# A change to a kernel

A Trainium2 kernel in raw Bass. Each change is traced through the code before it is run; then its result is given, and at the end why.

## The inputs

From the reference program:

~~~python
kernel_name = 'mk_adaln_attn_ffn_d1_seqx_r8_e214e0'
~~~

The reference program's inputs, by name, type and shape:

~~~text
x: float32 [8, 128, 512]
itok_B_0_7: int32 [8]
itok_B_0_23: int32 [8]
L0_cond_W: float32 [512, 512]
L0_cond_Wr: float32 [8, 512]
L0_cond_A: float32 [8, 16, 512]
L0_cond_B: float32 [8, 512, 16]
L0_attn_up_w: float32 [128, 512]
L0_attn_gate_w: float32 [128, 512]
L0_attn_local_point: float32 [128]
L0_attn_local_approx_output: float32 [512, 128]
L0_attn_fuse_weight: float32 [512, 128, 6]
L0_attn_discount_factor: float32 [6]
L0_attn_ffn_gate_w: float32 [1248, 512]
L0_attn_ffn_up_w: float32 [1248, 512]
L0_attn_ffn_down_w: float32 [512, 1248]
L0_cond2_W: float32 [512, 512]
L0_cond2_b: float32 [512]
L0_cond2_lora_As: float32 [32, 512, 16]
L0_cond2_lora_Bs: float32 [32, 16, 512]
L0_ffn_w1: float32 [1376, 512]
L0_ffn_w3: float32 [1376, 512]
L0_ffn_w2: float32 [512, 1376]
L0_ffn_lora_A1: float32 [16, 512]
L0_ffn_lora_B1: float32 [1376, 16]
L0_ffn_lora_A3: float32 [16, 512]
L0_ffn_lora_B3: float32 [1376, 16]
L0_ffn_lora_A2: float32 [16, 1376]
L0_ffn_lora_B2: float32 [512, 16]
~~~

## The kernel

This version passes the check below. Parts that the changes do not touch are left out, as marked.

~~~python
from contextlib import ExitStack
import concourse.bass as bass
from concourse import mybir
ALU = mybir.AluOpType
ACT = mybir.ActivationFunctionType
AX = mybir.AxisListType
F32 = mybir.dt.float32
F32R = mybir.dt.float32r
I32 = mybir.dt.int32
BF16 = mybir.dt.bfloat16
P = 128
BATCH, SEQ, D = 8, 128, 512
TOKENS = BATCH * SEQ
HALVES = 2
N = TOKENS // HALVES
TILES = N // P
KC = D // P
EXPERTS, RANK = 8, 16
SLOTS = 32
ORDERS = 6
THD = 2.5
F1, F2 = 1248, 1376
C1, C2 = -(-F1 // P), -(-F2 // P)
SCALING = 2.0
LANG_BIAS = 5.0
BIG = 3.0e38
P_CW = 0
P_CA = P_CW + KC
P_CB = P_CA + 1
P_UP = P_CB + 1
P_GATE = P_UP + 1
P_AP = P_GATE + 1
P_FFN = P_AP + 1 + ORDERS
RING = 4
WARM = 34
KS = 96
LO_A = slice(64, 96)
LO_B = slice(32, 64)
SU_LOADS = 6
S2_B = 3 * D
KB = TILES * RANK
TOP, BOTTOM = slice(0, KB), slice(KB, 2 * KB)
S_WR = 0
S_LP = S_WR + KC * EXPERTS
S_B2 = S_LP + 1
S_DISC = S_B2 + KC
S_REV = S_DISC + ORDERS
S_IOTA = S_REV + EXPERTS
S_MASK = S_IOTA + EXPERTS
S_ID = S_MASK + TILES
S_IDS = S_ID + P
S_COLS = S_IDS + BATCH
FIRST = [("x", 0, 0), ("w", 0, 0), ("x", 0, 1), ("x", 0, 2), ("w", 0, 1), ("x", 0, 3), ("x", 1, 0), ("x", 1, 1), ("w", 0, 2),
         ("x", 1, 2), ("x", 1, 3), ("w", 0, 3)]
OUTPUTS = [(0, 0, slice(0, N), 2), (1, 0, slice(0, N), 3), (0, 1, slice(0, N), 0), (1, 1, slice(0, N), 1),
           (0, 2, slice(0, N), 7), (0, 3, slice(0, N), 6), (1, 2, slice(0, N), 5), (1, 3, slice(0, N // 2), 4),
           (1, 3, slice(N // 2, N), 2)]
BLOCKS = [(s,) + b for s in range(2)
          for b in [("u", 0), ("u", 1), ("u", 2), ("u", 3), ("u", 4), ("d", 0), ("d", 1),
                    ("u", 5), ("u", 6), ("u", 7), ("u", 8), ("d", 2), ("d", 3), ("u", 9)] + [("u", 10), ("e", 0)] * s]
F2 = 14
LAST, END = F2 - 1, len(BLOCKS) - 1
CHUNKS = (C1, 11)
TAIL = (8, 10)
POS = {(s, c): q for q, (s, kind, c) in enumerate(BLOCKS) if kind == "u"}
SLOT = [p % RING for p in range(P_FFN)]
P_ONE, P_TWO, BLOCK_PIECES = {}, {}, []
for _q in range(F2):
    for _n in range(2):
        (P_ONE, P_TWO)[_n][_q] = len(SLOT)
        BLOCK_PIECES.append((_n, _q))
        SLOT.append(((0, 1), (3, 2))[_q % 2][_n])
P_S13 = len(SLOT)
P_S2 = P_S13 + 1
P_TAIL = P_S2 + 4
P_W2 = P_TAIL + 2
SLOT += [0, 1, 4, 5, 3, 2, 0, 1, 4, 5, 3]
for _q in range(F2, len(BLOCKS)):
    P_ONE[_q], P_TWO[_q] = len(SLOT), len(SLOT) + 1
    SLOT += ((0, 1), (3, 2))[_q % 2]
P_END = len(SLOT)
SLOT.append(0)
PIECES = len(SLOT)
PLANE = 7 * 256
PART1 = (slice(0, 256), slice(1536, 1792))
PART2 = (slice(256, 1792), slice(0, 1536))
RAW1 = (slice(0, 256), slice(3840, 4096))
RAW2 = (slice(512, 2048), slice(2048, 3584))
RAWS = {"A11": (0, 3840), "A21": (256, 3584), "A12": (512, 3328), "A22": (768, 3072)}
SUM_AT = (1024, 2048)
SUMS = {"S1": 0, "S3": 256, "S4": 512, "S2": 768}
OPERAND = {"A11": (0, 1536), "A12": (256, 1280), "A22": (512, 1024),
           "S1": (768, 0), "S3": (1024, 256), "S4": (1280, 512), "S2": (1536, 768)}
B11, B21, B22, T1, T2, T3, T4 = range(7)
B12 = T4
G_SUM, G_SPLIT = {}, {}
_sums = _splits = 0
for _s in range(2):
    for _c in range(0, TAIL[_s], 2):
        for _k, _names in ((0, ("T1",)), (1, ("T2", "T3")), (1, ("T4",))):
            _sums += 1
            for _name in _names:
                G_SUM[_s, _c + _k, _name] = _sums
        for _k, _names in ((0, ("T1",)), (1, ("T2", "T3")), (1, ("B21", "B22")), (1, ("T4",))):
            _splits += 1
            for _name in _names:
                G_SPLIT[_s, _c + _k, _name] = _splits
    for _c in range(TAIL[_s], CHUNKS[_s]):
        for _h in range(2):
            _splits += 1
            G_SPLIT[_s, _c, _h] = _splits
MERGE = {}
for _what in [("block", _q) for _q in range(F2, END + 1)] + [("piece", 0)]:
    MERGE[_what] = len(MERGE)
MERGED = {("block", F2): 1, ("block", F2 + 1): 2, ("piece", 0): 3}
SHORT_A, SHORT_B, SHORT_C, SHORT_E, SHORT_D = (2, 0), (3, 1), (7, 6), (4, 6), (5, 7)
SU_AT = {F2 + 1: 2, F2 + 5: 3, F2 + 7: 4, F2 + 11: 5}
BANK_A, BANK_B, BANK_C, BANK_E = ((2, 4), (0, 2)), ((3, 5), (1, 3)), (1, 5), (0, 4)
def x_count(h, c):
    return KC * h + c + 1
def build(nc, x, slot_ids, small, pieces, parts, lora_a, lora_b, stk_up, out):
    with ExitStack() as ctx:
        def sb(name, shape, dt=F32):
            return ctx.enter_context(nc.sbuf_tensor(name, shape, dt))
        def sem(name):
            return ctx.enter_context(nc.semaphore(name))
        AT = 16512
        SLOT_BYTES = 2 * N * 4
        HT_AT, G_AT = AT, AT + 14 * SLOT_BYTES
        sb("arena", [P, 28 * SLOT_BYTES // 4])
        delta = sb("delta", [P, 2 * N])
        DELTA_AT = AT + 28 * SLOT_BYTES
        HT = nc.alloc_sbuf_tensor_at("HT", [P, 7, 2, 2, N], F32R, offset=HT_AT)
        G = nc.alloc_sbuf_tensor_at("G", [P, 14, 2, N], F32R, offset=G_AT)
        HF = nc.alloc_sbuf_tensor_at("HF", [P, HALVES, KC, N], F32, offset=HT_AT + T2 * 2 * SLOT_BYTES)
        HF2 = [nc.alloc_sbuf_tensor_at(f"HF2{g}", [P, 2, N], F32, offset=G_AT + g * SLOT_BYTES) for g in (5, 7, 9, 8)]
        X = sb("X", [P, HALVES, KC, N])
        WU = sb("WU", [P, 2, 2, PLANE], F32R)
        DW = G[:, 12:14]
        raw = sb("raw", [P, 8, N])
        T = sb("T", [P, 8, N])
        ga_raw = nc.alloc_sbuf_tensor_at("ga_raw", [P, BATCH * KC * RANK], F32, offset=DELTA_AT)
        S13 = sb("S13", [KS, D], F32R)
        S2 = sb("S2", [KS, 4 * D], F32R)
        SU = sb("SU", [KS, 4 * P], F32R)
        su_raw = sb("su_raw", [KS, 4 * P])
        WR = sb("WR", [P, KC, 2, EXPERTS], F32R)
        sm = sb("sm", [P, S_COLS])
        idf = sb("idf", [P, BATCH])
        slot_i = sb("slot_i", [1, BATCH], I32)
        slot_f = sb("slot_f", [1, 3, BATCH])
        slot_ok = sb("slot_ok", [1, BATCH], I32)
        warm = sb("warm", [P, P], BF16)
        unused = sb("unused", [P, 1])
        coef = sb("coef", [P, ORDERS])
        at = DELTA_AT + 2048
        lang = nc.alloc_sbuf_tensor_at("lang", [P, BATCH, EXPERTS], F32, offset=at)
        lg = nc.alloc_sbuf_tensor_at("lg", [P, BATCH, EXPERTS], F32, offset=at + 256)
        lg2 = nc.alloc_sbuf_tensor_at("lg2", [P, BATCH, EXPERTS], F32, offset=at + 512)
        eq = nc.alloc_sbuf_tensor_at("eq", [P, 2, BATCH, EXPERTS], F32, offset=at + 768)
        one1 = nc.alloc_sbuf_tensor_at("one1", [P, BATCH, EXPERTS], F32, offset=at + 1280)
        one2 = nc.alloc_sbuf_tensor_at("one2", [P, BATCH, EXPERTS], F32, offset=at + 1536)
        col = nc.alloc_sbuf_tensor_at("col", [P, 8, BATCH], F32, offset=at + 1792)
        PS = ctx.enter_context(nc.psum_tensor("PS", [P, 8, N], F32))
        PB = [PS[:, i, :] for i in range(8)]
        raw_flat = raw[:].rearrange("p a n -> p (a n)")
        wu_flat = WU[:].rearrange("p a b n -> p (a b n)")
        def wu_at(k):
            return wu_flat[:, k:k + 2 * N].rearrange("p (b n) -> p b n", b=2)
        XS = [[HT[:, T2 + k // 2, k % 2] for k in range(KC)], [G[:, KC + k] for k in range(KC)]]
        CW = [G[:, k] for k in range(KC)]
        CA, CB, UPW, GATEW = G[:, 8], G[:, 9], DW[:, 0], DW[:, 1]
        GATED = [G[:, 10], G[:, 11]]
        APW = [wu_at(2 * N * m) for m in range(ORDERS + 1)]
        TERM = [[G[:, 2 * m + h] for m in range(ORDERS + 1)] for h in range(HALVES)]
        H = [[HT[:, (B11, B21)[c // 2], c % 2] for c in range(KC)], [HT[:, (B12, B22)[c // 2], c % 2] for c in range(KC)]]
        XS2 = [[HT[:, T1 + k // 2, k % 2] for k in range(KC)], [HT[:, T4, 0], HT[:, T4, 1], G[:, 10], G[:, 11]]]
        W2 = [G[:, 2 * k] for k in range(KC)]
        A2S = G[:, 8]
        B2S = DW
        MASKED = [G[:, 1], G[:, 3]]
        gb_raw = T[:, 6:8, :]
        LT = T[0:2 * EXPERTS, 6:8, :]
        HFQ = [{B11: HF[:, 0, 0:2], B21: HF[:, 0, 2:4], B12: HF[:, 1, 0:2], B22: HF[:, 1, 2:4]},
               {B11: HF2[0][:], B21: HF2[1][:], B12: HF2[2][:], B22: HF2[3][:]}]
        LOGITS, LOWB, GATEST = (0, 2), (1, 6), (2, 0)
        LOGITST = LOGITS[0]
        BASE1 = ((3, 7, 4, 5), (0, 1, 2, 3))
        UPB, GATEB = (4, 6), (5, 7)
        APB = ((0, 1, 2, 3), (4, 5, 6, 7))
        DOWNB = ((6, 7, 2, 4), (5, 0, 3, 1))
        LOW2B = (6, 7)
        BASE2 = ((2, 4, 5, 0), (1, 3, 5, 4))
        x_in = [[sem(f"x_in{h}{c}") for c in range(KC)] for h in range(HALVES)]
        small_in = sem("small_in")
        slots_in = sem("slots_in")
        raw_in = [sem(f"raw_in{s}") for s in range(RING + 2)]
        sum_in, sum_two = [sem("sum_in0"), sem("sum_in1")], [sem("sum_two0"), sem("sum_two1")]
        sums_in = sem("sums_in")
        lora_a_in, lora_b_in = sem("lora_a_in"), sem("lora_b_in")
        su_in = sem("su_in")
        out_done = sem("out_done")
        warm_ready = sem("warm_ready")
        logits_t_done = sem("logits_t_done")
        logits_done = sem("logits_done")
        low_done = sem("low_done")
        gates_t_done = sem("gates_t_done")
        base_done = sem("base_done")
        upgate_done = sem("upgate_done")
        order_done = sem("order_done")
        approx_done = sem("approx_done")
        p1_done, p2_done, p3_done, p4_done = sem("p1_done"), sem("p2_done"), sem("p3_done"), sem("p4_done")
        p5_done, p6_done, p7_done = sem("p5_done"), sem("p6_done"), sem("p7_done")
        down1_done, down2_done = sem("down1_done"), sem("down2_done")
        merge_done = sem("merge_done")
        hi_first = sem("hi_first")
        stacked_low = sem("stacked_low")
        hi_w = sem("hi_w")
        hi_x = sem("hi_x")
        hi_wr = sem("hi_wr")
        hi_low = sem("hi_low")
        hi_base = sem("hi_base")
        hi_quad = sem("hi_quad")
        hi_term = sem("hi_term")
        hi_t = sem("hi_t")
        hi_g = sem("hi_g")
        silu = [sem("silu0"), sem("silu1")]
        copied_ab, copied_bc, copied_e = sem("copied_ab"), sem("copied_bc"), sem("copied_e")
        hi_x1 = sem("hi_x1")
        hi_lora = sem("hi_lora")
        hi_su = sem("hi_su")
        coef_done = sem("coef_done")
        logits_copied = sem("logits_copied")
        exp_done = sem("exp_done")
        gates_copied = sem("gates_copied")
        abs_done = sem("abs_done")
        wr_ready = sem("wr_ready")
        lang_done = sem("lang_done")
        slots_ok = sem("slots_ok")
        first_ready = sem("first_ready")
        w_ready = sem("w_ready")
        x_ready = sem("x_ready")
        low_mul = sem("low_mul")
        low_ready = sem("low_ready")
        base_ready = sem("base_ready")
        logits_read = sem("logits_read")
        gap_done = sem("gap_done")
        gates_done = sem("gates_done")
        delta_done = sem("delta_done")
        term_mul = sem("term_mul")
        term_ready = sem("term_ready")
        res_added = sem("res_added")
        t_made = sem("t_made")
        t_ready = sem("t_ready")
        sums_done = sem("sums_done")
        added_b, added_d = sem("added_b"), sem("added_d")
        g_mul = [sem("g_mul0"), sem("g_mul1")]
        g_ready = sem("g_ready")
        g_summed = sem("g_summed")
        out_a, out_b, out_c, out_d = sem("out_a"), sem("out_b"), sem("out_c"), sem("out_d")
        x1_done = sem("x1_done")
        x1_ready = sem("x1_ready")
        lora_ready = sem("lora_ready")
        su_ready = sem("su_ready")
        merged = sem("merged")
        delta_out, merged_in = sem("delta_out"), sem("merged_in")
        out_ready = sem("out_ready")
        dve_step = sem("dve_step")
        def f32(ap):
            return ap.bitcast(F32)
        def raw_slot(p):
            k = (0, 1, 6, 7, 2, 3)[SLOT[p]]
            return raw[:, k, :]
        def raw_count(p):
            return 16 * SLOT[:p + 1].count(SLOT[p])
        def before_in_slot(p):
            return max([q for q in range(p) if SLOT[q] == SLOT[p]] or [P_TWO[LAST - 1]])
        def term_count(h, m):
            return 2 * (m - 1) + h + 1
        def split_count(h, m):
            return 2 * h + m + 1 if m < 2 else 2 * m + h + 1
        def a2_part(h, part):
            return A2S[:, h, :].rearrange("p (k a b r) -> p k a b r", k=KC, a=2, b=TILES)[:, :, part]
        def a2_raw(h):
            return (ga_raw[:, h * KC * KB:(h + 1) * KC * KB]
                    .rearrange("p (b k r) -> p k b r", k=KC, b=TILES))
        def base2(h, c):
            return KC * (HALVES + h) + c + 1
        def t_count(k):
            return 6 + 3 * k
        def unit(s, c):
            return C1 * s + c
        def side(q):
            return BLOCKS[q][0]
        def is_up(q):
            return BLOCKS[q][1] == "u"
        def number(q):
            return BLOCKS[q][2]
        def chunk_of(q):
            return side(q), number(q)
        def outputs(q):
            return 4 * side(q) + number(q) + 1
        def outputs_ab(q):
            return outputs(q) - side(q)
        def second_down(q):
            return not is_up(q) and not is_up(q - 1)
        def w_set(q):
            return (q + side(q)) % 2
        def sum_region(q):
            a = SUM_AT[q % 2]
            return raw_flat[:, a:a + 1024]
        def merge_region(q):
            a = 3072 * (q % 2)
            return raw_flat[:, a:a + 1024]
        def merged_by_dma(q):
            return q - F2 - 1
        def a_free(q):
            return (silu[0], unit(*chunk_of(q)) + 1) if is_up(q) else (out_a, outputs_ab(q))
        def b_free(q):
            return (silu[1], unit(*chunk_of(q)) + 1) if is_up(q) else (out_b, outputs_ab(q))
        def c_free(q):
            return (g_mul[0], unit(*chunk_of(q)) + 1) if is_up(q) else (out_c, outputs(q))
        def a_wait(q):
            return {0: (res_added, 3), 1: (res_added, 5), F2: (hi_base, base2(0, 3)),
                    F2 + 1: (hi_base, base2(0, 0))}.get(q) or a_free(q - 2)
        def b_wait(q):
            return {0: (res_added, 4), 1: (res_added, 6), F2: (hi_base, base2(1, 0)),
                    F2 + 1: (hi_base, base2(1, 1))}.get(q) or b_free(q - 2)
        def c_wait(q):
            return {0: (res_added, 2), F2: (hi_base, base2(1, 2))}.get(q) or c_free(q - 1)
        def e_wait(q):
            return {0: (res_added, 1), F2: (hi_base, base2(1, 3))}.get(q) or (copied_e, q)
        def bank_a(q):
            return PB[BANK_A[side(q)][q % 2]]
        def bank_b(q):
            return PB[BANK_B[side(q)][q % 2]]
        def bank_c(q):
            return PB[BANK_C[side(q)]]
        def bank_e(q):
            return PB[BANK_E[side(q)]]
        def g_op(s, c, op):
            return G[:, 2 * op + c // 2 % 2]
        def g_ops(s, c, op, step, part):
            a = 2 * op + c // 2 % 2
            return G[:, a:a + 2 * step + 1:2 * step, part, :]
        def tail_g(s, c, h):
            return G[:, ((1, 7), (3, 5))[c - TAIL[s]][h]]
        def tail_w(j):
            return wu_at(2 * N * j)
        def tail_w2():
            return G[:, 3]
        block = ctx.enter_context(nc.Block())
        @block.sync
        def _(sp):
            for kind, h, c in FIRST:
                if kind == "x":
                    sp.dma_start(X[:, h, c, :], x[h, c]).then_inc(x_in[h][c], 16)
                else:
                    sp.dma_start(raw_slot(P_CW + c), pieces[P_CW + c]).then_inc(raw_in[SLOT[P_CW + c]], 16)
            for p in range(RING, PIECES):
                k, q = BLOCK_PIECES[p - P_FFN] if P_FFN <= p < P_S13 else (None, None)
                if k == 1:
                    if q > 1:
                        sp.wait_ge(w_ready, P_TWO[q - 2] + 1)
                    sp.dma_start(sum_region(q), parts[q][:, 0:1024]).then_inc(sum_in[q % 2], 16)
                sp.wait_ge(w_ready, before_in_slot(p) + 1)
                if k == 0:
                    a11 = slice(256 * (q % 2), 256 * (q % 2) + 256)
                    sp.dma_start(raw_slot(p)[:, a11], pieces[p][:, a11]).then_inc(raw_in[SLOT[p]], 16)
                else:
                    sp.dma_start(raw_slot(p), pieces[p]).then_inc(raw_in[SLOT[p]], 16)
            for n, (h, c, cols, _) in enumerate(OUTPUTS):
                sp.wait_ge(out_ready, n + 1)
                sp.dma_start(out[h, c, :, cols], X[:, h, c, cols]).then_inc(out_done, 16)
            sp.wait_ge(out_done, 16 * len(OUTPUTS))
        @block.gpsimd
        def _(pool):
            pool.dma_start(sm[:], small).then_inc(small_in, 16)
            pool.dma_start(slot_i[:], slot_ids).then_inc(slots_in, 16)
            pool.wait_ge(slots_ok, 1)
            for b in range(BATCH):
                s = pool.value_load(slot_ok[0:1, b:b + 1], min_val=0, max_val=SLOTS - 1)
                pool.dma_start(ga_raw[:, b * KC * RANK:(b + 1) * KC * RANK], lora_a[s]).then_inc(lora_a_in, 16)
            pool.dma_start(su_raw[:], stk_up[0]).then_inc(su_in, 16)
            def sums_by_dma(q):
                k, n, at = q % 2, q // 2 + 1, SUM_AT[q % 2]
                pool.wait_ge(sum_in[k], 16 * n)
                pool.dma_start(raw_flat[:, at:at + 768], parts[q][:, 1024:1792], accum_op=ALU.add).then_inc(sum_two[k], 16)
            for q in range(F2):
                sums_by_dma(q)
            pool.wait_ge(g_ready, G_SPLIT[0, TAIL[0] - 1, "T4"])
            for b in range(BATCH):
                s = pool.value_load(slot_ok[0:1, b:b + 1], min_val=0, max_val=SLOTS - 1)
                for row in (b % TILES * RANK, KB + b % TILES * RANK):
                    pool.dma_start(gb_raw[row:row + RANK, b // TILES, :], lora_b[s]).then_inc(lora_b_in, 16)
            def su_load(q):
                pool.wait_ge(su_ready, q)
                pool.dma_start(su_raw[:], stk_up[q]).then_inc(su_in, 16)
            def merge_by_dma(q):
                for p in (P_ONE[q], P_TWO[q]):
                    pool.wait_ge(raw_in[SLOT[p]], raw_count(p))
                pool.wait_ge(delta_out, merged_by_dma(q))
                pool.dma_start(merge_region(q), delta[:], accum_op=ALU.add).then_inc(merged_in, 16)
            for q in range(1, 3):
                su_load(q)
            for q in range(F2 + 2, END + 1):
                if q in (F2 + 5, F2 + 9, F2 + 11):
                    su_load({F2 + 5: 3, F2 + 9: 4, F2 + 11: 5}[q])
                merge_by_dma(q)
        @block.scalar
        def _(act):
            def copy(o, i):
                return nc.scalar.activation(o, i, ACT.Copy)
            def x_hi(h, c):
                act.wait_ge(x_in[h][c], 16)
                copy(XS[h][c][:, 0, :], X[:, h, c, :]).then_inc(hi_x, 1)
            def w_hi(p, dst):
                act.wait_ge(raw_in[SLOT[p]], raw_count(p))
                copy(dst[:, 0, :], raw_slot(p)).then_inc(hi_w, 1)
            def gate_low(h):
                act.wait_ge(low_mul, h + 1)
                copy(GATED[h][:, 0, :], T[:, 2 + h, :]).then_inc(hi_low, 1)
            def base_hi(h, c):
                act.wait_ge(base_done, KC * h + c + 1)
                hi = copy(H[h][c][:, 0, :], PB[BASE1[h][c]][:])
                if h == 0:
                    hi = copy(HF[:, 0, c, :], PB[BASE1[h][c]][:])
                hi.then_inc(hi_base, 1)
            act.wait_ge(warm_ready, 1)
            nc.scalar.activation(unused[:], warm[:, 0:1], ACT.Exp)
            for kind, h, c in FIRST:
                if kind == "x":
                    x_hi(h, c)
                elif c:
                    w_hi(P_CW + c, CW[c])
                else:
                    act.wait_ge(raw_in[P_CW], raw_count(P_CW))
                    copy(CW[0][:, 0, 0:P], raw_slot(P_CW)[:, 0:P]).then_inc(hi_first, 1)
                    copy(CW[0][:, 0, P:], raw_slot(P_CW)[:, P:]).then_inc(hi_w, 1)
                    act.wait_ge(small_in, 16)
                    copy(WR[:, :, 0, :], sm[:, S_WR:S_WR + KC * EXPERTS].rearrange("p (k e) -> p k e", k=KC)).then_inc(hi_wr, 1)
            w_hi(P_CA, CA)
            w_hi(P_CB, CB)
            nc.scalar.activation(coef[:], sm[:, S_DISC:S_DISC + ORDERS], ACT.Exp, scale=-1.0).then_inc(coef_done, 1)
            for h in range(HALVES):
                act.wait_ge(logits_t_done, h + 1)
                copy(LT[:, h, :], PB[LOGITS[h]][0:2 * EXPERTS, :]).then_inc(logits_copied, 1)
            act.wait_ge(gap_done, 1)
            nc.scalar.activation(col[:, 5, :], col[:, 4, :], ACT.Exp).then_inc(exp_done, 1)
            for h in range(HALVES):
                act.wait_ge(gates_t_done, h + 1)
                copy(T[:, h, :], PB[GATEST[h]][:]).then_inc(gates_copied, 1)
            for h in range(HALVES):
                gate_low(h)
            for c in range(KC):
                base_hi(0, c)
# ... lines 457 to 483 left out
            def t_hi(op, src, made, count):
                act.wait_ge(t_made, made)
                copy(HT[:, op, :, 0, :], src).then_inc(hi_t, 1)
# ... lines 487 to 520 left out
            def s13_hi():
                act.wait_ge(raw_in[SLOT[P_S13]], raw_count(P_S13))
                copy(S13[:], raw_slot(P_S13)[0:KS]).then_inc(hi_w, 1)
            def s2_hi(k):
                act.wait_ge(raw_in[SLOT[P_S2 + k]], raw_count(P_S2 + k))
                copy(S2[:, k * D:(k + 1) * D], raw_slot(P_S2 + k)[0:KS]).then_inc(hi_w, 1)
            def copy_ab(q):
                act.wait_ge(*b_wait(q))
                act.wait_ge(p1_done, q + 1)
                copy(bank_b(q), bank_a(q)).then_inc(copied_ab, 1)
            def copy_bc(q):
                act.wait_ge(*c_wait(q))
                act.wait_ge(p6_done, q + 1)
                copy(bank_c(q), bank_b(q)).then_inc(copied_bc, 1)
# ... lines 535 to 539 left out
            def silu_of(n, h, bank):
                if n:
                    act.wait_ge(g_mul[h], n)
                nc.scalar.activation(T[:, h, :], bank, ACT.Silu).then_inc(silu[h], 1)
            def block_silu(q, h):
                if is_up(q):
                    act.wait_ge((p2_done, p3_done)[h], q + 1)
                    silu_of(unit(*chunk_of(q)), h, (bank_a, bank_b)[h](q))
            def tail_g_hi(s, c, h):
                act.wait_ge(g_mul[h], unit(s, c) + 1)
                copy(tail_g(s, c, h)[:, 0, :], T[:, 2 + h, :]).then_inc(hi_g, 1)
            def t1_hi(s, c):
                act.wait_ge(g_summed, G_SUM[s, c, "T1"])
                copy(g_ops(s, c, B11, T1, 0), T[:, 2:7:4, :]).then_inc(hi_g, 1)
            def t23_hi(s, c):
                act.wait_ge(g_summed, G_SUM[s, c, "T2"])
                copy(g_ops(s, c, T2, 1, 0), T[:, 6:8, :]).then_inc(hi_g, 1)
            def b2_hi(s, c):
                for h in range(HALVES):
                    act.wait_ge(g_mul[h], unit(s, c) + 1)
                copy(g_ops(s, c, B21, 1, 0), T[:, 2:4, :]).then_inc(hi_g, 1)
            def t4_hi(s, c):
                act.wait_ge(g_summed, G_SUM[s, c, "T4"])
                copy(g_op(s, c, T4)[:, 0, :], T[:, 2, :]).then_inc(hi_g, 1)
# ... lines 564 to 651 left out
            def x1_hi(h):
                for c in range(KC):
                    act.wait_ge(x1_done, KC * h + c + 1)
                    copy(XS2[h][c][:, 0, :], X[:, h, c, :]).then_inc(hi_x1, 1)
            act.wait_ge(lora_a_in, 16 * BATCH)
            for h in range(HALVES):
                copy(a2_part(h, 0), a2_raw(h)).then_inc(hi_lora, 1)
            x1_hi(0)
            x1_hi(1)
            act.wait_ge(lora_b_in, 2 * 16 * BATCH)
            copy(B2S[:, :, 0, :], gb_raw).then_inc(hi_lora, 1)
            copy(B2S[TOP, :, 1, :], gb_raw[TOP]).then_inc(hi_lora, 1)
            su_hi(0)
            def low_hi(h):
                act.wait_ge(low_mul, HALVES + h + 1)
                copy(MASKED[h][:, 0, :], T[:, h, :]).then_inc(hi_low, 1)
                copy(MASKED[h][BOTTOM, 1, :], T[TOP, h, :]).then_inc(stacked_low, 1)
            def base2_out(h, c):
                act.wait_ge(base_done, base2(h, c))
                nc.scalar.activation(HFQ[1][((B11, B21), (B12, B22))[h][c // 2]][:, c % 2, :], PB[BASE2[h][c]][:], ACT.Identity,
                                     bias=sm[:, S_B2 + c:S_B2 + c + 1]).then_inc(hi_base, 1)
            def quad_hi(op, n):
                act.wait_ge(hi_base, n)
                copy(HT[:, op, :, 0, :], HFQ[1][op]).then_inc(hi_quad, 1)
            def quad_half_hi(op, k, n):
                act.wait_ge(hi_base, n)
                copy(HT[:, op, k, 0, :], HFQ[1][op][:, k, :]).then_inc(hi_quad, 1)
            def t_half_hi(op, k, src, n):
                act.wait_ge(t_made, n)
                copy(HT[:, op, k, 0, :], src).then_inc(hi_t, 1)
# ... lines 682 to 717 left out
        def _(dve):
            steps = [0]
            def step(ins):
                steps[0] += 1
                ins.then_inc(dve_step, 1)
                dve.wait_ge(dve_step, steps[0])
            V = nc.vector
            def lo(dst, full, hi):
                return V.tensor_tensor(dst, full, f32(hi), ALU.subtract)
            def x_lo(h, c):
                dve.wait_ge(hi_x, KC * h + c + 1)
                lo(XS[h][c][:, 1, :], X[:, h, c, :], XS[h][c][:, 0, :]).then_inc(x_ready, 1)
            def w_lo(p, dst):
                dve.wait_ge(hi_w, p + 1)
                lo(dst[:, 1, :], raw_slot(p), dst[:, 0, :]).then_inc(w_ready, 1)
            def small_col(a, n=1):
                return sm[:, a:a + n]
            full = [P, BATCH, EXPERTS]
            def over_e(ap):
                return ap.unsqueeze(2).to_broadcast(full)
# ... lines 738 to 744 left out
            def route():
                dve.wait_ge(logits_done, 1)
                ps = PB[LOGITST][:, 0:BATCH * 2 * EXPERTS].rearrange("p (t a e) -> p t a e", t=BATCH, a=2)
                step(V.scalar_tensor_tensor(lg2[:], lang[:], LANG_BIAS, ps[:, :, 0, :], ALU.mult, ALU.add))
                V.tensor_tensor(lg[:], ps[:, :, 1, :], lg2[:], ALU.add).then_inc(logits_read, 1)
# ... lines 750 to 754 left out
            def gates():
# ... lines 756 to 762 left out
                for h in range(HALVES):
                    own = one1[:, TILES * h:TILES * (h + 1), :].rearrange("p t e -> p (t e)").unsqueeze(2)
                    V.tensor_copy(T[:, 4 + h, :].rearrange("p (a r) -> p a r", r=RANK),
                                  own.to_broadcast([P, TILES * EXPERTS, RANK])).then_inc(gates_done, 1)
            def gate_low(h):
                dve.wait_ge(low_done, h + 1)
# ... lines 769 to 772 left out
            def base_lo(h, c):
                dve.wait_ge(hi_base, KC * h + c + 1)
                lo(H[h][c][:, 1, :], PB[BASE1[h][c]][:], H[h][c][:, 0, :]).then_inc(base_ready, 1)
            V.memset(warm[:], 0.0).then_inc(warm_ready, 1)
            for kind, h, c in FIRST:
# ... lines 778 to 781 left out
                else:
# ... lines 783 to 786 left out
                    dve.wait_ge(hi_wr, 1)
                    lo(WR[:, :, 1, :], sm[:, S_WR:S_WR + KC * EXPERTS].rearrange("p (k e) -> p k e", k=KC),
                       WR[:, :, 0, :]).then_inc(wr_ready, 1)
            dve.wait_ge(small_in, 16)
            step(V.tensor_copy(idf[:], small_col(S_IDS, BATCH).bitcast(I32)))
            V.tensor_tensor(lang[:], sm[:, S_IOTA:S_IOTA + EXPERTS].unsqueeze(1).to_broadcast([P, BATCH, EXPERTS]),
                            idf[:].unsqueeze(2).to_broadcast([P, BATCH, EXPERTS]), ALU.is_equal).then_inc(lang_done, 1)
            dve.wait_ge(lang_done, 1)
            w_lo(P_CA, CA)
# ... lines 796 to 826 left out
            def term_lo(h, m):
                dve.wait_ge(hi_term, split_count(h, m))
                src = T[:, 4 + 2 * h + m % 2, :] if m else PB[UPB[h]][:]
                lo(TERM[h][m][:, 1, :], src, TERM[h][m][:, 0, :]).then_inc(term_ready, 1)
# ... lines 831 to 850 left out
            def t_add(dst, a, b):
                V.tensor_tensor(dst, a, b, ALU.subtract).then_inc(t_made, 1)
            def t_neg(dst, a, b):
                V.scalar_tensor_tensor(dst, a, -1.0, b, ALU.mult, ALU.subtract).then_inc(t_made, 1)
            def t_lo(op, src, n):
                dve.wait_ge(hi_t, n)
                lo(HT[:, op, :, 1, :], src, HT[:, op, :, 0, :]).then_inc(t_ready, 1)
            def part1_lo(q):
                dve.wait_ge(hi_w, P_ONE[q] + 1)
                k, w = q % 2, WU[:, w_set(q)]
                lo(w[:, 1, PART1[k]], raw_flat[:, RAW1[k]], w[:, 0, PART1[k]]).then_inc(w_ready, 1)
            def part2_lo(q):
                dve.wait_ge(hi_w, P_TWO[q] + 1)
                k, w = q % 2, WU[:, w_set(q)]
                lo(w[:, 1, PART2[k]], raw_flat[:, RAW2[k]], w[:, 0, PART2[k]]).then_inc(w_ready, 1)
            def raws(q, name):
                a = RAWS[name][q % 2]
                return raw_flat[:, a:a + 256]
            def sum_at(q, name):
                a = SUM_AT[q % 2] + SUMS[name]
                return raw_flat[:, a:a + 256]
# ... lines 872 to 892 left out
            def tail_lo(j):
                w_lo(P_TAIL + j, tail_w(j))
            def add_b(q):
                dve.wait_ge(copied_bc, q + 1)
                dve.wait_ge(copied_e, q + 1)
                V.tensor_tensor(bank_b(q), bank_b(q), T[:, 4, :], ALU.add).then_inc(added_b, 1)
            def add_d(q):
                dve.wait_ge(p7_done, q + 1)
                V.tensor_tensor(T[:, 5, :], bank_c(q), T[:, 4, :], ALU.add).then_inc(added_d, 1)
            def g_home(s, c, h):
                return T[:, 7 if h and c < TAIL[s] and c % 2 == 0 else 2 + h, :]
# ... lines 904 to 916 left out
            def t1_sum(s, c):
                dve.wait_ge(g_mul[0], unit(s, c) + 1)
                dve.wait_ge(g_mul[1], unit(s, c) + 1)
                V.tensor_tensor(T[:, 6, :], T[:, 2, :], T[:, 7, :], ALU.subtract).then_inc(g_summed, 1)
# ... lines 921 to 925 left out
            def t4_sum(s, c):
                dve.wait_ge(g_ready, G_SPLIT[s, c, "B21"])
                V.scalar_tensor_tensor(T[:, 2, :], T[:, 6, :], -1.0, T[:, 2, :], ALU.mult, ALU.subtract).then_inc(g_summed, 1)
            def tail_g_lo(s, c, h):
                dve.wait_ge(hi_g, G_SPLIT[s, c, h])
                lo(tail_g(s, c, h)[:, 1, :], T[:, 2 + h, :], tail_g(s, c, h)[:, 0, :]).then_inc(g_ready, 1)
            def t1_lo(s, c):
                dve.wait_ge(hi_g, G_SPLIT[s, c, "T1"])
                lo(g_ops(s, c, B11, T1, 1), T[:, 2:7:4, :], g_ops(s, c, B11, T1, 0)).then_inc(g_ready, 1)
            def t23_lo(s, c):
                dve.wait_ge(hi_g, G_SPLIT[s, c, "T2"])
                lo(g_ops(s, c, T2, 1, 1), T[:, 6:8, :], g_ops(s, c, T2, 1, 0)).then_inc(g_ready, 1)
            def b2_lo(s, c):
                dve.wait_ge(hi_g, G_SPLIT[s, c, "B21"])
                lo(g_ops(s, c, B21, 1, 1), T[:, 2:4, :], g_ops(s, c, B21, 1, 0)).then_inc(g_ready, 1)
            def t4_lo(s, c):
                dve.wait_ge(hi_g, G_SPLIT[s, c, "T4"])
                lo(g_op(s, c, T4)[:, 1, :], T[:, 2, :], g_op(s, c, T4)[:, 0, :]).then_inc(g_ready, 1)
# ... lines 944 to 1021 left out
            def s13_lo():
                dve.wait_ge(hi_w, P_S13 + 1)
                V.tensor_tensor(S13[LO_A], raw_slot(P_S13)[LO_A], f32(S13[LO_A]), ALU.subtract).then_inc(w_ready, 1)
            def s2_lo(k):
                dve.wait_ge(hi_w, P_S2 + k + 1)
                rows, cols = LO_A if k < 3 else LO_B, slice(k * D, (k + 1) * D)
                V.tensor_tensor(S2[rows, cols], raw_slot(P_S2 + k)[rows], f32(S2[rows, cols]), ALU.subtract).then_inc(w_ready, 1)
            def su_lo(q):
                dve.wait_ge(hi_su, q + 1)
                V.tensor_tensor(SU[LO_B], su_raw[LO_B], f32(SU[LO_B]), ALU.subtract).then_inc(su_ready, 1)
# ... lines 1032 to 1045 left out
            def short_add_b(e):
                dve.wait_ge(copied_bc, END + e + 1)
                dve.wait_ge(copied_e, END + e + 1)
                V.tensor_tensor(PB[SHORT_B[e]], PB[SHORT_B[e]], T[:, SHORT_E[e], :], ALU.add).then_inc(added_b, 1)
            def short_add_d(e):
                dve.wait_ge(p7_done, END + e + 1)
                V.tensor_tensor(T[:, SHORT_D[e], :], PB[SHORT_C[e]], T[:, SHORT_E[e], :], ALU.add).then_inc(added_d, 1)
            def short_out_d(e):
                V.tensor_tensor(X[:, 1, 2 + e, :], X[:, 1, 2 + e, :], T[:, SHORT_D[e], :], ALU.subtract).then_inc(out_d, 1)
# ... lines 1055 to 1087 left out
            def x1_add(h, c):
                dve.wait_ge(down1_done, KC * h + c + 1)
                V.tensor_tensor(X[:, h, c, :], PB[DOWNB[h][c]][:], X[:, h, c, :], ALU.add).then_inc(x1_done, 1)
            def x1_lo(h, c):
                dve.wait_ge(hi_x1, KC * h + c + 1)
                lo(XS2[h][c][:, 1, :], X[:, h, c, :], XS2[h][c][:, 0, :]).then_inc(x1_ready, 1)
# ... lines 1094 to 1107 left out
            def mask_low(h):
                dve.wait_ge(low_done, HALVES + h + 1)
                mask = sm[:, S_MASK:S_MASK + TILES].unsqueeze(2).to_broadcast([P, TILES, P])
                V.scalar_tensor_tensor(T[:, h, :].rearrange("p (t n) -> p t n", t=TILES),
                                       PB[LOW2B[h]][:].rearrange("p (t n) -> p t n", t=TILES), SCALING, mask,
                                       ALU.mult, ALU.mult).then_inc(low_mul, 1)
                dve.wait_ge(hi_low, HALVES + h + 1)
                lo(MASKED[h][TOP, 1, :], T[TOP, h, :], MASKED[h][TOP, 0, :]).then_inc(low_ready, 1)
            q2 = HFQ[1]
            def quad_lo(op, n):
                dve.wait_ge(hi_quad, n)
                lo(HT[:, op, :, 1, :], q2[op], HT[:, op, :, 0, :]).then_inc(base_ready, 1)
            def quad_half_lo(op, k, n):
                dve.wait_ge(hi_quad, n)
                lo(HT[:, op, k, 1, :], q2[op][:, k, :], HT[:, op, k, 0, :]).then_inc(base_ready, 1)
            def t_half_lo(op, k, src, n):
                dve.wait_ge(hi_t, n)
                lo(HT[:, op, k, 1, :], src, HT[:, op, k, 0, :]).then_inc(t_ready, 1)
# ... lines 1126 to 1139 left out
            t_add(q2[B11], q2[B11], q2[B12])
            def t_sums(k):
                dve.wait_ge(hi_base, base2(1, 2 + k))
                t_neg(T[:, 6 + k, :], q2[B11][:, k, :], q2[B22][:, k, :])
                t_add(q2[B12][:, k, :], q2[B22][:, k, :], q2[B12][:, k, :])
            def t4_half_sum(k):
                dve.wait_ge(t_made, t_count(k))
                t_neg(q2[B21][:, k, :], T[:, 6 + k, :], q2[B21][:, k, :])
            dve.wait_ge(t_made, 5)
            t_sums(0)
            t4_half_sum(0)
            t_lo(T1, q2[B11], 5)
            quad_half_lo(B22, 0, 3)
            t_half_lo(T2, 0, T[:, 6, :], 6)
            t_sums(1)
            t_half_lo(T3, 0, q2[B12][:, 0, :], 7)
            t_half_lo(T2, 1, T[:, 7, :], 8)
            t4_half_sum(1)
            t_half_lo(T3, 1, q2[B12][:, 1, :], 9)
            quad_half_lo(B22, 1, 4)
            t_lo(T4, q2[B21], 10)
            add_b(F2)
            add_d(F2)
            mul1(1, 0)
            for q in range(F2 + 1, END):
                steady(q)
            mul0(1, 10)
            w_lo(P_END, tail_w2())
            short_add_b(0)
            tail_g_lo(1, 10, 0)
            short_add_b(1)
            for e in range(2):
                short_add_d(e)
            tail_g_lo(1, 10, 1)
            for e in range(2):
                dve.wait_ge(added_d, END + e + 1)
                short_out_d(e)
            for n, (h, c, cols, bank) in enumerate(OUTPUTS):
                if c == 1:
                    dve.wait_ge((out_a, out_b)[h], outputs_ab(END - 4))
                elif c == 0:
                    dve.wait_ge((out_c, out_d)[h], outputs(END - 4))
                elif h:
                    dve.wait_ge(out_d, outputs(END - 3) + c - 1)
                else:
                    dve.wait_ge(*((out_a, outputs_ab(END - 3)) if c == 2 else (out_c, outputs(END - 3))))
                dve.wait_ge(down2_done, n + 1)
                V.tensor_tensor(X[:, h, c, cols], X[:, h, c, cols], PB[bank][:, cols],
                                ALU.add if c < 2 else ALU.subtract).then_inc(out_ready, 1)
        @block.tensor
        def _(pe):
            def product(o, w, xx, cols, start, stop):
                pe.matmul(o, w[:, 1, cols], xx[:, 0, :], start=start, stop=False)
                pe.matmul(o, w[:, 0, cols], xx[:, 1, :], start=False, stop=False)
                return pe.matmul(o, w[:, 0, cols], xx[:, 0, :], start=False, stop=stop)
            def more_product(o, w, xx, cols, stop):
                pe.matmul(o, w[:, 1, cols], xx[:, 0, :], start=False, stop=False, skip_group_check=True)
                pe.matmul(o, w[:, 0, cols], xx[:, 1, :], start=False, stop=False, skip_group_check=True)
                return pe.matmul(o, w[:, 0, cols], xx[:, 0, :], start=False, stop=stop, skip_group_check=True)
            def chunk(k):
                return slice(k * P, (k + 1) * P)
            def logits(h, k):
                bank, xk = PB[LOGITS[h]], XS[h][k]
                if k:
                    pe.matmul(bank[0:EXPERTS, :], WR[:, k, 0, :], xk[:, 1, :], start=False, stop=False,
                              skip_group_check=True)
                mm = pe.matmul(bank[0:2 * EXPERTS, :], WR[:, k, :, :].rearrange("p a e -> p (a e)"), xk[:, 0, :],
                               start=(k == 0), stop=(k == KC - 1))
                if k == 0:
                    pe.matmul(bank[0:EXPERTS, :], WR[:, k, 0, :], xk[:, 1, :], start=False, stop=False,
                              skip_group_check=True)
                if k == KC - 1:
                    mm.then_inc(logits_t_done, 1)
            def transpose_logits():
                for h in range(HALVES):
                    pe.wait_ge(logits_copied, HALVES)
                    for t in range(TILES):
                        a = (TILES * h + t) * 2 * EXPERTS
                        mm = pe.transpose(PB[LOGITST][:, a:a + 2 * EXPERTS], LT[:, h, chunk(t)],
                                          sm[0:2 * EXPERTS, S_ID:S_ID + 2 * EXPERTS])
                mm.then_inc(logits_done, 1)
            def low_rank(h, w, bank, ready, count, between=None):
                for k in range(KC):
                    if k == KC - 1 and between:
                        between()
                    pe.wait_ge(ready, count(h, k))
                    mm = product(PB[bank][:], w, XS[h][k], chunk(k), k == 0, k == KC - 1)
                mm.then_inc(low_done, 1)
            def base(xs, banks, ws, p0, frees):
                for k in range(KC):
                    pe.wait_ge(w_ready, p0 + k + 1)
                    for o in range(KC):
                        if k == 0 and frees[o] is not None:
                            pe.wait_ge(*frees[o])
                        product(PB[banks[o]][:], ws[k], xs[k], chunk(o), k == 0, False)
            def add_low(h, banks, w, low, n):
                pe.wait_ge(low_ready, n)
                for o in range(KC):
                    product(PB[banks[o]][:], w, low, chunk(o), False, True).then_inc(base_done, 1)
            def transpose_gates(h):
                pe.wait_ge(gates_done, h + 1)
                for t in range(TILES):
                    mm = pe.transpose(PB[GATEST[h]][:, chunk(t)], T[:, 4 + h, chunk(t)], sm[:, S_ID:S_ID + P])
                mm.then_inc(gates_t_done, 1)
            pe.wait_ge(warm_ready, 1)
            for _ in range(WARM):
                pe.matmul(PB[LOGITS[1]][:, 0:P], warm[:], warm[:], start=True, stop=True)
            def first_product():
                bank = PB[BASE1[0][0]]
                pe.wait_ge(hi_x, 1)
                pe.wait_ge(hi_first, 1)
                pe.matmul(bank, CW[0][:, 0, chunk(0)], XS[0][0][:, 0, :], start=True, stop=False)
                pe.wait_ge(x_ready, 1)
                pe.matmul(bank, CW[0][:, 0, chunk(0)], XS[0][0][:, 1, :], start=False, stop=False)
                pe.wait_ge(first_ready, 1)
                pe.matmul(bank, CW[0][:, 1, chunk(0)], XS[0][0][:, 0, :], start=False, stop=False)
            def base_0(k, between=None):
                if k:
                    pe.wait_ge(x_ready, x_count(0, k))
                    pe.wait_ge(w_ready, P_CW + k + 1)
                for o in range(KC):
                    if k == 0 and o == 0:
                        first_product()
                        continue
                    if k == 0 and o == 1:
                        pe.wait_ge(w_ready, P_CW + 1)
                    if o == 2 and between:
                        between()
                    product(PB[BASE1[0][o]], CW[k], XS[0][k], chunk(o), k == 0, False)
            base_0(0)
            pe.wait_ge(wr_ready, 1)
            for k in range(KC - 1):
                pe.wait_ge(x_ready, x_count(0, k))
                logits(0, k)
            base_0(1)
            pe.wait_ge(x_ready, x_count(0, KC - 1))
            logits(0, KC - 1)
            for k in range(KC):
                pe.wait_ge(x_ready, x_count(1, k))
                logits(1, k)
            base_0(2, transpose_logits)
            base_0(3)
            pe.wait_ge(w_ready, P_CA + 1)
            def transpose_both():
                pe.wait_ge(logits_read, 1)
                for h in range(HALVES):
                    transpose_gates(h)
            low_rank(0, CA, LOWB[0], x_ready, x_count, transpose_both)
            low_rank(1, CA, LOWB[1], x_ready, x_count)
            pe.wait_ge(w_ready, P_CB + 1)
            add_low(0, BASE1[0], CB, GATED[0], 1)
            base(XS[1], BASE1[1], CW, P_CW, [(gates_copied, 2), (low_mul, 1), (gates_copied, 1), (base_ready, 1)])
            frees = {0: (base_ready, 3), 1: (base_ready, 4), 2: (low_mul, 2), 3: (base_ready, 2)}
# ... lines 1293 to 1324 left out
            T_READY = {0: {"p5": 1, "p6": 3, "p7": 4}, F2: {"p5": 5, "p6": 8, "p7": 9, "p4": 10}}
            QUAD_READY = {"p1": 1, "p2": 2, "p3": 4}
# ... lines 1327 to 1360 left out
            def p7(q):
                pe.wait_ge(copied_bc, q + 1)
                operand_ready(q, "p7", "T3")
                product_of(q, "S3", T3, bank_c(q), False).then_inc(p7_done, 1)
            def p3(q):
                pe.wait_ge(added_b, q + 1)
                operand_ready(q, "p3", "B22")
                product_of(q, "S4", B22, bank_b(q), False).then_inc(p3_done, 1)
            def p4(q):
                pe.wait_ge(added_d, q + 1)
                operand_ready(q, "p4", "T4")
                product_of(q, "A22", T4, bank_c(q), False).then_inc(p4_done, 1)
# ... lines 1373 to 1388 left out
            def short_5(e):
                pe.wait_ge(copied_e, END + e)
                short(e, "S1", T1, PB[4], True).then_inc(p5_done, 1)
            def short_2(e):
                pe.wait_ge(g_ready, G_SPLIT[1, 9, "B21"])
                short(e, "A12", B21, PB[SHORT_A[e]], False).then_inc(p2_done, 1)
            def short_7(e):
                pe.wait_ge(copied_bc, END + e + 1)
                short(e, "S3", T3, PB[SHORT_C[e]], False).then_inc(p7_done, 1)
            def short_3(e):
                pe.wait_ge(added_b, END + e + 1)
                short(e, "S4", B22, PB[SHORT_B[e]], False).then_inc(p3_done, 1)
            def short_4(e):
                pe.wait_ge(added_d, END + e + 1)
                pe.wait_ge(g_ready, G_SPLIT[1, 9, "T4"])
                short(e, "A22", T4, PB[SHORT_C[e]], False).then_inc(p4_done, 1)
# ... lines 1405 to 1437 left out
            TAIL_FREE = ((None, None, None, a_free(LAST)), (b_free(LAST), (copied_e, LAST + 1), None, c_free(LAST)))
# ... lines 1439 to 1560 left out
                    mm = more_product(PB[bank], tail_w2(), tail_g(1, 10, h), chunk((o + 2) % KC), True)
                else:
                    pe.wait_ge(*(c_free(END - 1) if o == 2 else (copied_e, END + 2) if bank == 4 else (out_ready, 1)))
                    mm = product(PB[bank][:, cols], tail_w2(), tail_g(1, 10, h)[:, :, cols], chunk((o + 2) % KC), True, True)
                mm.then_inc(down2_done, 1)
def kernel(**inputs):
    import numpy as np
    import concourse.bacc as bacc
    from concourse.bass_utils import run_bass_kernel_spmd
    a = {k: np.asarray(v) for k, v in inputs.items()}
    def by_chunk(w):
        return w.T.reshape(-1, P, w.shape[0]).transpose(1, 0, 2)
    def padded(w, rows):
        return np.concatenate([w, np.zeros((rows - w.shape[0],) + w.shape[1:], w.dtype)])
    def wide(w):
        return np.concatenate([w, np.zeros((w.shape[0], D - w.shape[1]), w.dtype)], axis=1)
    xs = a["x"].reshape(HALVES, N, KC, P).transpose(0, 2, 3, 1)
    pieces = list(by_chunk(a["L0_cond_W"]).transpose(1, 0, 2))
    pieces.append(by_chunk(a["L0_cond_A"].reshape(EXPERTS * RANK, D)).reshape(P, D))
    pieces.append(a["L0_cond_B"].transpose(0, 2, 1).reshape(EXPERTS * RANK, D))
    pieces.append(by_chunk(a["L0_attn_up_w"]).reshape(P, D))
    pieces.append(by_chunk(a["L0_attn_gate_w"]).reshape(P, D))
    pieces.append(a["L0_attn_local_approx_output"].T)
    pieces += list(a["L0_attn_fuse_weight"].transpose(2, 1, 0))
    def ffn(gate, up, down, chunks):
        g, u = (by_chunk(padded(w, chunks * P)).reshape(P, KC, chunks, P) for w in (gate, up))
        down = padded(down.T, chunks * P).reshape(chunks, P, D)
        def up_piece(c, k, odd):
            pair = [w[:, 2 * k:2 * k + 2, c].reshape(P, D // 2) for w in (g, u)]
            return np.concatenate(pair[::-1] if odd else pair, axis=1)
        return up_piece, down
    def block_pieces(up_piece, down, q):
        _, what, c = BLOCKS[q]
        if what == "u":
            return [up_piece(c, k, q % 2) for k in range(2)]
        if what == "e":
            return [np.roll(down[j], D // 2, axis=1) for j in (8, 9)]
        first = 4 * (c // 2)
        rows = [[first + k, first + 2 + k] for k in range(2)]
        return [np.concatenate([down[j][:, o * P:(o + 1) * P] for o in (2 * (c % 2), 2 * (c % 2) + 1)
                                for j in rows[k]], axis=1) for k in range(2)]
    def first_ffn():
        up_piece, down = ffn(a["L0_attn_ffn_gate_w"], a["L0_attn_ffn_up_w"], a["L0_attn_ffn_down_w"], C1)
        blocks, parts = [], []
        for q in range(F2):
            two = block_pieces(up_piece, down, q)
            blocks.append(two)
            (a11, a21), (a12, a22) = ([t[:, :256], t[:, 256:]][::-1 if q % 2 else 1] for t in two)
            parts.append(np.concatenate([a21, a11, a12, a22, a22, a21, a22], axis=1))
        return [blocks[q][n] for n, q in BLOCK_PIECES], list(down[TAIL[0]:]), parts
    def second_ffn():
        up_piece, down = ffn(a["L0_ffn_w1"], a["L0_ffn_w3"], a["L0_ffn_w2"], C2)
        return [piece for q in range(F2, len(BLOCKS)) for piece in block_pieces(up_piece, down, q)] + [np.roll(w, D // 2, axis=1) for w in down[TAIL[1]:]]
    a13 = np.concatenate([a["L0_ffn_lora_A1"], a["L0_ffn_lora_A3"]])
    a2 = padded(a["L0_ffn_lora_A2"].T, C2 * P).T
    stacks = [np.concatenate([w] * 3) for w in
              [a13] + [padded(wide(a2[:, k:k + D]), 32) for k in range(0, C2 * P, D)] + [padded(np.roll(a["L0_ffn_lora_B2"].T, D // 2, axis=1), 32)]]
    firsts, tail, parts = first_ffn()
    pieces += firsts + [padded(w, P) for w in stacks] + tail + list(by_chunk(a["L0_cond2_W"]).transpose(1, 0, 2))
    pieces += second_ffn()
    pieces = np.stack(pieces)
    assert len(pieces) == PIECES
    b1, b3 = (padded(a[k], C2 * P).T.reshape(RANK, C2, P) for k in ("L0_ffn_lora_B1", "L0_ffn_lora_B3"))
    stk_up = np.zeros((SU_LOADS, 2, 2 * RANK, 2, P), np.float32)
    for c in range(C2):
        for k, b in enumerate((b1, b3)):
            stk_up[c // 2, c % 2, k * RANK:(k + 1) * RANK, k if c % 2 == 0 else 1 - k] = b[:, c]
    stk_up = stk_up.transpose(0, 2, 1, 3, 4).reshape(SU_LOADS, 2 * RANK, 4 * P)
    small = np.concatenate([
        by_chunk(a["L0_cond_Wr"]).reshape(P, KC * EXPERTS),
        a["L0_attn_local_point"].reshape(P, 1),
        a["L0_cond2_b"].reshape(KC, P).T,
        np.broadcast_to(a["L0_attn_discount_factor"], (P, ORDERS)),
        np.broadcast_to((EXPERTS - np.arange(EXPERTS)).astype(np.float32), (P, EXPERTS)),
        np.broadcast_to(np.arange(EXPERTS).astype(np.float32), (P, EXPERTS)),
        np.equal.outer(np.arange(P) // RANK % TILES, np.arange(TILES)).astype(np.float32),
        np.eye(P, dtype=np.float32),
        np.broadcast_to(a["itok_B_0_7"].astype(np.int32).view(np.float32), (P, BATCH)),
    ], axis=1)
    arrays = {
        "x": xs,
        "slot_ids": a["itok_B_0_23"].reshape(1, BATCH),
        "small": small,
        "pieces": pieces,
        "parts": np.stack(parts),
        "lora_a": a["L0_cond2_lora_As"].reshape(SLOTS, KC, P, RANK).transpose(0, 2, 1, 3).reshape(SLOTS, P, KC * RANK),
        "lora_b": a["L0_cond2_lora_Bs"],
        "stk_up": np.concatenate([stk_up] * 3, axis=1),
    }
    nc = bacc.Bacc("TRN2", target_bir_lowering=False, num_devices=1)
    given, args = {}, []
    for name, v in arrays.items():
        v = np.ascontiguousarray(v)
        given[f"in_{name}"] = v
        args.append(nc.dram_tensor(f"in_{name}", v.shape, mybir.dt.from_np(v.dtype), kind="ExternalInput").ap())
    args.append(nc.dram_tensor("out_x", (HALVES, KC, P, N), F32, kind="ExternalOutput").ap())
    build(nc, *args)
    got = run_bass_kernel_spmd(nc, [given], core_ids=[0]).results[0]["out_x"]
    return got.transpose(0, 3, 1, 2).reshape(BATCH, SEQ, D)
~~~

## The check

Each version is built for the chip and then run in the instruction-level simulator with its race detector on. The run must end, and the outputs must be finite and agree with the reference within bounds. A version can fail by a data race, a semaphore race, a deadlock, NaN or inf, wrong values, a read of memory that it has not written, or a refusal by the build. The simulator fills memory that was never written with NaN and refuses most reads of bytes that still belong to an earlier tile.

## Change 1, to the kernel above

~~~diff
--- before.py
+++ after.py
@@ -47,9 +47,9 @@
 S_REV = S_DISC + ORDERS
 S_IOTA = S_REV + EXPERTS
 S_MASK = S_IOTA + EXPERTS
-S_ID = S_MASK + TILES
-S_IDS = S_ID + P
-S_COLS = S_IDS + BATCH
+S_IDS = S_MASK + TILES
+S_ID = S_IDS + BATCH
+S_COLS = S_ID + P
 FIRST = [("x", 0, 0), ("w", 0, 0), ("x", 0, 1), ("x", 0, 2), ("w", 0, 1), ("x", 0, 3), ("x", 1, 0), ("x", 1, 1), ("w", 0, 2),
          ("x", 1, 2), ("x", 1, 3), ("w", 0, 3)]
 OUTPUTS = [(0, 0, slice(0, N), 2), (1, 0, slice(0, N), 3), (0, 1, slice(0, N), 0), (1, 1, slice(0, N), 1),
@@ -375,8 +375,10 @@
             sp.wait_ge(out_done, 16 * len(OUTPUTS))
         @block.gpsimd
         def _(pool):
-            pool.dma_start(sm[:], small).then_inc(small_in, 16)
+            pool.dma_start(sm[:, 0:S_ID], small[:, 0:S_ID]).then_inc(small_in, 16)
             pool.dma_start(slot_i[:], slot_ids).then_inc(slots_in, 16)
+            pool.wait_ge(x_in[0][1], 16)
+            pool.dma_start(sm[:, S_ID:S_COLS], small[:, S_ID:S_COLS]).then_inc(small_in, 16)
             pool.wait_ge(slots_ok, 1)
             for b in range(BATCH):
                 s = pool.value_load(slot_ok[0:1, b:b + 1], min_val=0, max_val=SLOTS - 1)
@@ -1213,6 +1215,7 @@
             def transpose_logits():
                 for h in range(HALVES):
                     pe.wait_ge(logits_copied, HALVES)
+                    pe.wait_ge(small_in, 32)
                     for t in range(TILES):
                         a = (TILES * h + t) * 2 * EXPERTS
                         mm = pe.transpose(PB[LOGITST][:, a:a + 2 * EXPERTS], LT[:, h, chunk(t)],
@@ -1634,8 +1637,8 @@
         np.broadcast_to((EXPERTS - np.arange(EXPERTS)).astype(np.float32), (P, EXPERTS)),
         np.broadcast_to(np.arange(EXPERTS).astype(np.float32), (P, EXPERTS)),
         np.equal.outer(np.arange(P) // RANK % TILES, np.arange(TILES)).astype(np.float32),
+        np.broadcast_to(a["itok_B_0_7"].astype(np.int32).view(np.float32), (P, BATCH)),
         np.eye(P, dtype=np.float32),
-        np.broadcast_to(a["itok_B_0_7"].astype(np.int32).view(np.float32), (P, BATCH)),
     ], axis=1)
     arrays = {
         "x": xs,
~~~

### Trace

1. The hunks in order.
   - Constants: `S_IDS` now follows `S_MASK`, then `S_ID`, then `S_COLS`. This touches the columns of `sm` and `small`.
   - gpsimd: the one load of `sm` becomes two, columns `0:S_ID` and `S_ID:S_COLS`. A wait on `x_in[0][1]` stands before the second. Both loads add 16 to `small_in`.
   - tensor: `transpose_logits` gains `pe.wait_ge(small_in, 32)`.
   - host: the ids and the identity swap places in `small`.

2. Layout. N = 512 and TILES = 4. `S_WR` = 0, `S_LP` = 32, `S_B2` = 33, `S_DISC` = 37, `S_REV` = 43, `S_IOTA` = 51, `S_MASK` = 59, `S_IDS` = 63, `S_ID` = 71, `S_COLS` = 199. The host order is Wr 32, point 1, b 4, discount 6, rev 8, iota 8, mask 4, ids 8, eye 128, which adds up to 199. Names and data agree, and the size is unchanged. The two loads cover 0:71 and 71:199 with no overlap and no gap, so every column is written.

3. Legality. Both sides are fp32 with 128 partitions, dim 0 steps one row, and the last dim is contiguous. The source is a slice of the DRAM AP with a row pitch of 199 elements. The gpsimd queue already issued this copy whole. Nothing here is refused.

4. Can the new pool wait hang? `x_in[0][1]` is raised by sync's third load, `("x", 0, 1)` in `FIRST`. Nothing before it in sync's stream waits. It reaches 16 once, and `wait_ge` consumes nothing. The pool then goes on to `slots_ok`, whose producer is a left-out line. The printed DVE lines before it wait, among others, on the first load, `hi_*` and `small_in` at 16, none of which needs the pool's later work. The wait for 32 is met once both loads land. No cycle shows.

5. Who reads the identity? `transpose_logits` reads `sm[0:16, S_ID:S_ID + 16]` after `small_in` >= 32, which is the full total 16 + 16, so both loads have landed by then. `transpose_gates` reads `sm[:, S_ID:S_ID + P]`, called from `transpose_both` in `low_rank(0, ...)`. That comes after `base_0(2, transpose_logits)` in the same tensor stream, so the wait for 32 has passed. The identity reads are closed.

6. Who reads the first part? ScalarE: `act.wait_ge(small_in, 16)`, then the copy into `WR[:, :, 0, :]` from columns 0:32. VectorE: `dve.wait_ge(small_in, 16)`, then `V.tensor_copy(idf[:], small_col(S_IDS, BATCH)...)` from columns 63:71, then `lang` from `S_IOTA`. All these columns are in the first load. The threshold 16 is meant to say that load 1 has landed.

7. Does 16 still mean that? Before the change `small_in` had one producer of 16, so 16 was its final value. Now there are two producers. The pool issues load 1, then `slot_i`, then waits only for `x_in[0][1]`, then issues load 2. Does that wait order load 1's completion before load 2? Its increments come from a sync load of `x[0, 1]`, issued with no dependence on `small_in`. It says nothing about load 1. No `wait_ge(small_in, 16)` stands in the pool's stream before load 2.

8. Does the shared gpsimd queue give the order? By the Trainium skill's DMA page, a DMA runs on up to 16 engines that finish independently, each posting its own +1. When two DMAs in flight share a semaphore, a wait for the first total can pass through the second's early increments. SWDGE has all 16 engines post. Example: load 1 has posted 12 and load 2 has posted 4, so `small_in` = 16 while four engines' share of load 1 is missing. ScalarE would then copy router weights from unwritten partitions of `sm`. Per-engine order does not help, since the counts of different engines mix.

9. Could the readers' waits be ordered before load 2 by something else? ScalarE's wait comes after `x_hi(0, 0)` and the copies of `CW[0]`; the pool's load 2 depends on none of these. VectorE's wait comes later still. Neither engine signals the pool before load 2, so both waits at 16 can be met by increments of either load.

10. Contrast with other shared semaphores. `lora_a_in` and `lora_b_in` have several loads in flight, but the printed waits ask for the totals `16 * BATCH` and `2 * 16 * BATCH`. `out_done` is waited at its total. `raw_in` reuse is held by `w_ready`, and `su_in` by `su_ready`. Only `small_in` has an intermediate threshold with unordered increments.

11. Weighing. Layout, identity reads, legality and progress close. The fault is that `wait_ge(small_in, 16)` on two engines can be satisfied by a mix of two unordered DMAs. A data race on `sm` would be its consequence, but the ambiguous wait is the fault itself and holds whatever the timing of the simulated run. Forecast: the race detector reports a semaphore race on `small_in`.

Verdict before the run: it fails with a semaphore race (chance of passing: 10 in 100).

### Result

The version failed with a semaphore race.

~~~text
SemaphoreRace: Pool (I-295) increments semaphore 108:small_in from 16 to 32 and is not ordered after Activation (I-635)'s wait for it >= 16, which can be met by Pool (I-292) (incremented it to 16) and also by this update: on hardware the wait may pass after either.
~~~

## Trying a fix

Steps 7 to 9 found this fault. Pool (I-292) is the load of columns 0:S_ID, Pool (I-295) the load of S_ID:S_COLS, and Activation (I-635) ScalarE's wait for small_in >= 16. The repair must put I-295's issue after I-292's completed count of 16.

~~~diff
--- before.py
+++ after.py
@@ -378,4 +378,5 @@
             pool.dma_start(sm[:, 0:S_ID], small[:, 0:S_ID]).then_inc(small_in, 16)
             pool.dma_start(slot_i[:], slot_ids).then_inc(slots_in, 16)
+            pool.wait_ge(small_in, 16)
             pool.wait_ge(x_in[0][1], 16)
             pool.dma_start(sm[:, S_ID:S_COLS], small[:, S_ID:S_COLS]).then_inc(small_in, 16)
~~~

With the added wait, only the first load can bring `small_in` to 16, and every increment of the second is ordered after it. The waits at 16 on ScalarE and VectorE become unambiguous, as does TensorE's wait at 32. The first load depends on nothing, so the new wait adds no cycle, no memory and no semaphore. What remains is a left-out reader of the identity columns, or another fault the first one hid; both look unlikely. Chance of passing: 91 in 100.

The patched version passed the check.

The run confirms that the patched version clears the check, though it was not run on a chip. The added `pool.wait_ge(small_in, 16)` cures the fault. It gives up the overlap of the two loads of `sm`, and holds the pool there until the first lands. "The repair must put I-295's issue after I-292's completed count" is too strong: a semaphore of its own for the second load, awaited in `transpose_logits`, would do too. TensorE's wait at 32 did not become unambiguous through the patch: 32 is the full total of both loads, so it was unambiguous already, as step 5 says.

## Why change 1 failed

An increment that a wait for at least a count did not count is safe when it is ordered after that wait, or after the increments that the wait counted. The Trainium skill's DMA page gives the reason: completions of two DMAs in flight on one semaphore mix. It reports stale reads on trn2 from this, so a chip can be harmed too; that harm was not run here. Before the change one load fed `small_in`, so 16 was its total.

The trace in hindsight. Steps 7 to 9 decided it, and they hold. The column sums (`S_IDS` 63, `S_ID` 71, `S_COLS` 199) recount correctly. Step 10's "Only `small_in` has an intermediate threshold" reaches past the print: the waits on `sum_two` and `merged_in` are left out. Step 4 rests partly on the left-out producer of `slots_ok`. The patched version keeps the new layout, the split load and the pool's wait on `x_in[0][1]`, so it settles in the simulator the doubts about hanging and operand legality.

To carry over. When one DMA is split in two, check every existing wait on its semaphore: where both parts add to it, a threshold that was the total becomes an intermediate value. That is safe for readers of the first part alone when the second DMA is issued after the first's completion or after those waits. Otherwise raise the threshold to the new total, or give the second DMA its own semaphore.
